# A change to a kernel

A Trainium2 kernel in Tile for eight cores. Each change is traced through the code before it is run; then its result is given, and at the end why.

## The reference

~~~python
import numpy as np
import jax
import jax.numpy as jnp
def _softmax(x, axis=-1):
    return jax.nn.softmax(x, axis=axis)
def _gelu(x):
    return jax.nn.gelu(x, approximate=True)
def _silu(x):
    return jax.nn.silu(x)
def _sigmoid(x):
    return jax.nn.sigmoid(x)
def _layernorm(x, axis=-1, eps=1e-05):
    m = jnp.mean(x, axis=axis, keepdims=True)
    v = jnp.var(x, axis=axis, keepdims=True)
    return (x - m) / jnp.sqrt(v + eps)
def _scatter_add(tgt, idx, src, axis=0):
    return tgt.at[idx].add(src)
def _segment_sum(src, seg, n):
    return jax.ops.segment_sum(src, seg, n)
kernel_name = 'mk_recurrent_d1_jaxref_r8_89405d'
def setup_float32(seed: int=0):
    np.random.seed(seed)
    _w = jnp.asarray
    def _L0_attn_setup():
        import jax, jax.numpy as jnp
        import numpy as np
        D = 128
        H = 16
        DH = D // H
        key = jax.random.key(0)
        ks = jax.random.split(key, 7)
        s = 0.02
        return {'z': jax.random.normal(ks[0], (8, 128, D), dtype=jnp.float32), 'ln_w': jnp.ones((D,), dtype=jnp.float32), 'ln_b': jnp.zeros((D,), dtype=jnp.float32), 'W_qkv': jax.random.normal(ks[1], (D, 3 * D), dtype=jnp.float32) * s, 'b_qkv': jnp.zeros((3 * D,), dtype=jnp.float32), 'W_proj': jax.random.normal(ks[2], (D, D), dtype=jnp.float32) * s, 'b_proj': jnp.zeros((D,), dtype=jnp.float32)}
    _L0_attn_in = _L0_attn_setup()
    def _L0_ffn_setup():
        import jax, jax.numpy as jnp
        import numpy as np
        from jax import lax
        D = 128
        H = 512
        E = 8
        TOPK = 2
        key = jax.random.key(0)
        ks = jax.random.split(key, 7)
        s = 0.02
        return {'x': jax.random.normal(ks[0], (2, 256, D), dtype=jnp.float32), 'W1': jax.random.normal(ks[1], (E, D, H), dtype=jnp.float32) * s, 'b1': jnp.zeros((E, H), dtype=jnp.float32), 'W2': jax.random.normal(ks[2], (E, H, D), dtype=jnp.float32) * s, 'b2': jnp.zeros((E, D), dtype=jnp.float32), 'Wr': jax.random.normal(ks[3], (D, E), dtype=jnp.float32) * s, 'br': jnp.zeros((E,), dtype=jnp.float32)}
    _L0_ffn_in = _L0_ffn_setup()
    _d = {'L0_attn_z': _L0_attn_in['z'], 'L0_attn_ln_w': _L0_attn_in['ln_w'], 'L0_attn_ln_b': _L0_attn_in['ln_b'], 'L0_attn_W_qkv': _L0_attn_in['W_qkv'], 'L0_attn_b_qkv': _L0_attn_in['b_qkv'], 'L0_attn_W_proj': _L0_attn_in['W_proj'], 'L0_attn_b_proj': _L0_attn_in['b_proj'], 'L0_ffn_W1': _L0_ffn_in['W1'], 'L0_ffn_b1': _L0_ffn_in['b1'], 'L0_ffn_W2': _L0_ffn_in['W2'], 'L0_ffn_b2': _L0_ffn_in['b2'], 'L0_ffn_Wr': _L0_ffn_in['Wr'], 'L0_ffn_br': _L0_ffn_in['br']}
    _x0 = _d['L0_attn_z']
    _d['L0_attn_z'] = jax.random.normal(jax.random.fold_in(jax.random.key(0), 1), (4, 1024, 128), dtype=_x0.dtype)
    del _x0
    return _d
def reference_float32(L0_attn_z, L0_attn_ln_w, L0_attn_ln_b, L0_attn_W_qkv, L0_attn_b_qkv, L0_attn_W_proj, L0_attn_b_proj, L0_ffn_W1, L0_ffn_b1, L0_ffn_W2, L0_ffn_b2, L0_ffn_Wr, L0_ffn_br):
    def _L0_attn_ref(z, ln_w, ln_b, W_qkv, b_qkv, W_proj, b_proj):
        import jax, jax.numpy as jnp
        import numpy as np
        D = 128
        H = 16
        DH = D // H
        b, n, d = z.shape
        mu = jnp.mean(z, axis=-1, keepdims=True)
        var = jnp.var(z, axis=-1, keepdims=True)
        zn = (z - mu) / jnp.sqrt(var + 1e-05) * ln_w + ln_b
        qkv = (zn @ W_qkv + b_qkv).reshape(b, n, 3, H, DH)
        q = qkv[:, :, 0].transpose(0, 2, 1, 3)
        k = qkv[:, :, 1].transpose(0, 2, 1, 3)
        v = qkv[:, :, 2].transpose(0, 2, 1, 3)
        scale = 1.0 / jnp.sqrt(jnp.asarray(DH, dtype=z.dtype))
        scores = jnp.einsum('bhqd,bhkd->bhqk', q, k) * scale
        attn = jax.nn.softmax(scores, axis=-1)
        msa = jnp.einsum('bhqk,bhkd->bhqd', attn, v)
        msa_cat = msa.transpose(0, 2, 1, 3).reshape(b, n, d)
        out = msa_cat @ W_proj + b_proj
        return z + out
    def _L0_ffn_ref(x, W1, b1, W2, b2, Wr, br):
        import jax, jax.numpy as jnp
        import numpy as np
        from jax import lax
        D = 128
        H = 512
        E = 8
        TOPK = 2
        B, S, _ = x.shape
        xf = x.reshape(-1, D)
        logits = xf @ Wr + br
        topv, _ = lax.top_k(logits, TOPK)
        thresh = topv[:, TOPK - 1:TOPK]
        masked = jnp.where(logits >= thresh, logits, -jnp.inf)
        weights = jax.nn.softmax(masked, axis=-1)
        h = jax.nn.gelu(jnp.einsum('td,edh->eth', xf, W1) + b1[:, None, :], approximate=False)
        expert_out = jnp.einsum('eth,ehd->etd', h, W2) + b2[:, None, :]
        out = jnp.einsum('etd,te->td', expert_out, weights)
        return out.reshape(B, S, D)
    x = L0_attn_z
    xn = _layernorm(x, axis=-1)
    s = _L0_attn_ref(xn, L0_attn_ln_w, L0_attn_ln_b, L0_attn_W_qkv, L0_attn_b_qkv, L0_attn_W_proj, L0_attn_b_proj)
    g = _silu(_L0_ffn_ref(xn, L0_ffn_W1, L0_ffn_b1, L0_ffn_W2, L0_ffn_b2, L0_ffn_Wr, L0_ffn_br))
    x = x + s * g
    return x
_drawn_inputs = setup_float32
def setup_float32(seed=0):
    import zlib
    import numpy as np
    out = dict(_drawn_inputs(seed))
    spreads = {'L0_attn_ln_w': (1.0, 0.6),
     'L0_attn_ln_b': (0.0, 0.8),
     'L0_attn_b_qkv': (0.0, 0.8),
     'L0_attn_b_proj': (0.0, 0.8),
     'L0_ffn_b1': (0.0, 0.8),
     'L0_ffn_b2': (0.0, 0.1),
     'L0_ffn_br': (0.0, 0.1)}
    factors = {'L0_attn_W_qkv': 8.0, 'L0_attn_W_proj': 8.0, 'L0_ffn_W1': 2.961, 'L0_ffn_W2': 2.671}
    for name, (base, spread) in spreads.items():
        noise = np.random.default_rng([zlib.crc32(name.encode()), seed]).standard_normal(out[name].shape)
        drawn = base * np.exp(spread * noise) if base else spread * noise
        out[name] = jnp.asarray(drawn.astype(out[name].dtype))
    for name, factor in factors.items():
        out[name] = (out[name] * factor).astype(out[name].dtype)
    return out
def setup_inputs():
    return {k: jnp.asarray(v).astype(jnp.bfloat16) for k, v in setup_float32(0).items()}
def reference(**inputs):
    out = reference_float32(**{k: v.astype(jnp.float32) for k, v in inputs.items()})
    return jax.tree.map(lambda v: v.astype(jnp.bfloat16), out)
~~~

## The kernel

This version passes the check below. Parts that the changes do not touch are left out, as marked.

~~~python
import math
from contextlib import ExitStack
import concourse.bass as bass
import concourse.tile as tile
from concourse import mybir
from concourse.libnrt import (
    PhysicalAddress,
    get_dma_mask_from_physical,
    logical_to_physical_core_id,
)
FP32 = mybir.dt.float32
BF16 = mybir.dt.bfloat16
I32 = mybir.dt.int32
I16 = mybir.dt.int16
# ... lines 15 to 17 left out
P = 128
D = 128
H = 16
DH = 8
E = 8
HID = 512
EPS = 1e-5
LOG2E = 1.4426950408889634
QSCALE = 128.0 * LOG2E / math.sqrt(DH)
EXP_SCALE = math.log(2.0) / 128.0
EXP_STEPS = (0, 43, 85)
EXP_W = (331 / 1024, 259.5 / 1024, 206 / 1024)
# ... lines 30 to 35 stand in the diff
    nc = tc.nc
    out = outs[0]
    z = ins["L0_attn_z"]
    ET = mybir.EngineType
    pid = nc.sync.partition_id()
    half = nc.sync.snap(pid % 2)
    off_own = half * 512
    off_oth = 512 - half * 512
    ctx = ExitStack()
    order_ctx = ExitStack()
# ... lines 46 to 57 stand in the diff
    w1 = const.tile([P, E, HID], BF16, name="w1")
    w2 = const.tile([P, E, 4, D], BF16, name="w2")
    wqkv = const.tile([P, 3 * D], BF16, name="wqkv")
    wp = const.tile([P, D], BF16, name="wp")
    wr = const.tile([P, E], BF16, name="wr")
    b2 = const.tile([E, D], BF16, name="b2")
# ... lines 64 to 66 left out
    bqk = const.tile([1, 2 * D], BF16, name="bqk")
    bpb = const.tile([P, D], BF16, name="bpb")
    brb = const.tile([P, E], BF16, name="brb")
    W1 = ins["L0_ffn_W1"]
    W2 = ins["L0_ffn_W2"]
    row = lambda ap: ap.rearrange("(o c) -> o c", o=1)
    col = lambda ap: ap.rearrange("(p o) -> p o", o=1)
    nc.sync.dma_start(out=xall[:, 0:4, :], in_=z[0, bass.ds(off_own, 512), :].rearrange("(p n) d -> p n d", n=4))
    nc.sync.dma_start(out=xall[:, 4:8, :], in_=z[0, bass.ds(off_oth, 512), :].rearrange("(p n) d -> p n d", n=4))
    def load_w1(eng, e0, e1):
        eng.dma_start(out=w1raw[:, e0:e1, :], in_=W1[e0:e1].rearrange("e d h -> d e h"))
        eng.dma_start(out=w1last[0:127, e0:e1, :],
                      in_=W1[e0:e1, 127, :].rearrange("(o e) h -> o e h", o=1).broadcast_to([127, e1 - e0, HID]))
    def load_w2(eng, e0, e1):
        eng.dma_start(out=w2[:, e0:e1], in_=W2[e0:e1].rearrange("e (p c) d -> p e c d", c=4))
    nc.scalar.preload_act_table(ACT.Sqrt)
    nc.scalar.dma_start(out=wr[:], in_=ins["L0_ffn_Wr"][:, :])
    nc.scalar.dma_start(out=brb[:], in_=row(ins["L0_ffn_br"]).broadcast_to([P, E]))
    nc.scalar.dma_start(out=lnw[:], in_=col(ins["L0_attn_ln_w"]))
    nc.scalar.dma_start(out=lnb[:], in_=col(ins["L0_attn_ln_b"]))
    nc.scalar.dma_start(out=bqk[:], in_=row(ins["L0_attn_b_qkv"][0:2 * D]))
    load_w1(nc.sync, 0, 2)
    nc.sync.dma_start(out=w1[127:128], in_=ins["L0_ffn_b1"].rearrange("(o e) h -> o e h", o=1))
    nc.sync.dma_start(out=wqkv[:], in_=ins["L0_attn_W_qkv"][:, :])
# ... lines 91 to 99 left out
    def zeros(shape, name, eng=None):
# ... lines 101 to 104 left out
    warm = const.tile([P, 512], BF16, name="warm")
    nc.vector.memset(warm[:], 0.0)
    vaugs = [nc_v.rearrange("p (c h r) -> p c h r", c=8, h=H)
             for nc_v in [zeros([P, 8 * H * 32], "vaug0", nc.vector)]]
    ident = zeros([P, P], "ident")
    nc.gpsimd.affine_select(out=ident, in_=ident, compare_op=ALU.not_equal, fill=1.0,
                            base=0, pattern=[[-1, P]], channel_multiplier=1)
# ... lines 112 to 115 left out
    wqp = zeros([P, 256], "wqp").rearrange("p (t b r) -> p t b r", t=2, b=8)
    wkp = zeros([P, 256], "wkp").rearrange("p (t b r) -> p t b r", t=2, b=8)
# ... lines 118 to 124 left out
    sel = zeros([P, P], "sel")
# ... lines 126 to 129 left out
    qmask = const.tile([P, 4], FP32, name="qmask")
    nc.vector.tensor_add(qmask[:], blk[:, 0:4], blk[:, 4:8])
    sel18 = const.tile([P, 2, 9], BF16, name="sel18")
    idq = ident.rearrange("p (jj ci r) -> p jj ci r", jj=2, ci=2)
    nc.gpsimd.tensor_add(sel18[:], idq[:, :, 0, 0:9], idq[:, :, 1, 0:9])
    vaug = vaugs[0]
    for i in range(len(EXP_W)):
        vaugs.append(const.tile([P, 8, H, 9], BF16, name=f"vaug{i + 1}"))
    nc.gpsimd.memset(vaug[:, :, :, 8:9], 1.0)
    zp = const.tile([P, 8, D], BF16, name="zp")
    xnT = const.tile([P, 512], BF16, name="xnT")
    xT = const.tile([P, 512], BF16, name="xT")
    znT = const.tile([P, 1024], BF16, name="znT")
    lnw32 = const.tile([P, 2], FP32, name="lnw32")
    rst = const.tile([P, 2, 8], FP32, name="rst")
    mv = const.tile([P, 8, 2], FP32, name="mv")
    vv = const.tile([P, 2, 8], FP32, name="vv")
    mean = mv[:, :, 0]
    bn = const.tile([P, 8, 6], FP32, name="bn")
    sq = const.tile([P, 2, 4], FP32, name="sq")
    def stats(n0, n1):
        for n in range(n0, n1):
            nc.vector.bn_stats(out=bn[:, n, :], in_=xall[:, n, :])
    def aggr(n0, n1):
        for n in range(n0, n1):
            nc.vector.bn_aggr(out=mv[:, n, :], in_=bn[:, n, :])
        nc.vector.tensor_scalar(out=vv[:, 0, n0:n1], in0=mv[:, n0:n1, 1], scalar1=EPS, scalar2=None, op0=ALU.add)
        nc.vector.tensor_scalar(out=vv[:, 1, n0:n1], in0=mv[:, n0:n1, 1], scalar1=1.0 + EPS, scalar2=EPS * EPS,
                                op0=ALU.mult, op1=ALU.add)
    def w1_less_last(eng, e0, e1):
        eng.tensor_sub(w1[0:127, e0:e1, :], w1raw[0:127, e0:e1, :], w1last[0:127, e0:e1, :])
    def apply(n):
        nc.vector.tensor_scalar(out=zp[:, n, :], in0=xall[:, n, :], scalar1=mv[:, n, 0:1],
                                scalar2=rst[:, 1, n:n + 1], op0=ALU.subtract, op1=ALU.mult)
    def transpose4(src, n0):
        tp = psA.tile([P, 512], BF16, name="tp", tag="av")
        for n in range(4):
# ... lines 167 to 175 stand in the diff
    stats(0, 4)
    aggr(0, 4)
    nc.scalar.activation(sq[:], vv[:, :, 0:4], ACT.Sqrt)
    nc.scalar.preload_act_table(ACT.Gelu)
    stats(4, 6)
    nc.vector.reciprocal(rst[:, :, 0:4], sq[:])
    for n in range(4):
        nc.vector.tensor_scalar(
            out=xn[:, n, 0:127], in0=xall[:, n, 0:127], scalar1=mv[:, n, 0:1],
            scalar2=rst[:, 0, n:n + 1], op0=ALU.subtract, op1=ALU.mult)
    tp = psA.tile([P, 512], BF16, name="tp", tag="av")
    for n in range(4):
        nc.tensor.transpose(tp[:, n * P:(n + 1) * P], xn[:, n, :], ident)
    bcol = const.tile([P, 4], FP32, name="bcol")
# ... lines 190 to 194 left out
    yacc = const.tile([P, 4, D], FP32, name="yacc")
    qp = const.tile([P, 2, 4, 512], BF16, name="qp")
    kp = const.tile([P, 2, 1024], BF16, name="kp")
    w1v = w1[:].rearrange("p e (h c) -> p e c h", c=4)
    def zn_half(hf):
        tp = transpose4(zp, hf * 4)
        nc.vector.tensor_scalar(out=znT[:, hf * 512:(hf + 1) * 512], in0=tp[:], scalar1=lnw32[:, 0:1],
                                scalar2=lnw32[:, 1:2], op0=ALU.mult, op1=ALU.add)
    def router():
        nc.vector.tensor_copy(swr[:], rps[:, 4, :])
        yield
        per_tok = lambda ap: ap.broadcast_to([P, 4, E])
        per_exp = lambda t: t[:].rearrange("p (o e) -> p o e", o=1).broadcast_to([P, 4, E])
        nc.vector.tensor_mul(lg[:], per_exp(swr), per_tok(mv[:, 0:4, 0:1]))
# ... lines 209 to 243 left out
    def b2_term():
# ... lines 245 to 250 left out
        for n in range(4):
            nc.tensor.matmul(yps[:, n, :], lhsT=wT[:, n * P:(n + 1) * P], rhs=b2[:], start=(n == 0), stop=True,
                             skip_group_check=True)
# ... lines 254 to 256 left out
    def qk_bias():
        bcol_ps = psA.tile([P, 4], FP32, name="bcol_ps", tag="av")
        for i, (bp_) in enumerate((bqp, bkp)):
# ... lines 260 to 262 left out
        nc.vector.tensor_copy(bcol[:], bcol_ps[:])
    class Gelu:
        def __init__(self, e, cp, hts):
            self.e, self.cp, self.hts = e, cp, hts
            self.lag = 1
        def fill(self):
            self.ps = psS.tile([P, 1024], FP32, name="hp", tag="S")
            for ci in range(2):
                c = self.cp * 2 + ci
                sl = self.ps[:, ci * 512:(ci + 1) * 512]
                nc.tensor.matmul(sl, lhsT=w1v[:, self.e, c, :], rhs=xnT[:], start=True, stop=True)
        def act(self):
            ht = htp.tile([P, 1024], BF16, name="ht", tag="ht")
            nc.scalar.activation(ht[:], self.ps[:], ACT.Gelu)
            self.hts[self.cp] = ht
        def use(self):
            if self.cp == 0:
                return
            e, hts = self.e, self.hts
            yps = psA.tile([P, 4, D], FP32, name="yps", tag="av")
            for n in range(4):
                for c in range(4):
                    nc.tensor.matmul(yps[:, n, :],
                                     lhsT=hts[c // 2][:, (c % 2) * 512 + n * P:(c % 2) * 512 + (n + 1) * P],
                                     rhs=w2[:, e, c, :], start=(n == 0 and c == 0), stop=(c == 3),
                                     skip_group_check=True)
            yw = ywp.tile([P, 4, D], FP32, name="yw", tag="yw") if e else yacc
            nc.vector.tensor_mul(yw[:], yps[:], wts[:, :, e:e + 1].broadcast_to([P, 4, D]))
            if e:
# ... lines 292 to 386 stand in the diff
            start = key not in att.av
            if start:
                att.av[key] = psA.tile([P, 2, 256], FP32, name="av", tag="av")
                att.left[key] = 8
            av = att.av[key]
            for t, (v, p) in enumerate(self.terms):
                for jj in range(2):
                    h = self.t * 8 + jj * 4 + self.i
                    for ci in range(2):
                        r = 32 * (jj * 2 + ci)
# ... lines 397 to 414 stand in the diff
                    for hp in range(2):
                        nc.tensor.matmul(self.ps[:, n, head(g, hp):head(g, hp) + 5:4, :],
                                         lhsT=self.att.ot[:, g, hp, n * P:(n + 1) * P],
# ... lines 418 to 425 stand in the diff
            n0 = self.qb * 2
            nc.vector.reciprocal(rd[:, n0:n0 + 2, :], self.ps[:, :, :, 8])
            self.on = work.tile([P, 2, D], BF16, name="on", tag="on")
            for n in range(2):
                nc.vector.tensor_tensor(out=self.on[:, n].rearrange("p (h r) -> p h r", h=H), in0=self.ps[:, n, :, 0:8],
                                        in1=rd[:, n0 + n].rearrange("p (h o) -> p h o", o=1).broadcast_to([P, H, 8]),
                                        op=ALU.mult)
        def use(self):
            pass
        def turn(self):
            self.tp = psA.tile([P, 256], BF16, name="tp", tag="av")
# ... lines 437 to 446 stand in the diff
                                 stop=True, skip_group_check=True)
        def combine(self):
            tmp = work.tile([P, 2, D], FP32, name="tmp", tag="tmp")
# ... lines 450 to 485 stand in the diff
    nm = const.tile([P, 4], FP32, name="nm")
    mine = const.tile([P, 4, D], BF16, name="mine")
    def make_crow():
# ... lines 489 to 505 stand in the diff
    att = Att(qp, rden)
    gelus = [Gelu(e, cp, hts) for e, hts in enumerate([{} for _ in range(E)]) for cp in range(2)]
    def setup():
        nc.gpsimd.tensor_copy(wqp[:, :, :, 0:8], wqkv[:, 0:128].rearrange("p (t b r) -> p t b r", t=2, b=8))
        nc.gpsimd.tensor_copy(wkp[:, :, :, 0:8], wqkv[:, 128:256].rearrange("p (t b r) -> p t b r", t=2, b=8))
# ... lines 511 to 514 left out
    nc.scalar.copy(xT[:], tpx[:])
    rps = psA.tile([P, 5, E], FP32, name="rps", tag="av")
# ... lines 517 to 521 left out
    after = nc.vector.tensor_copy(xnT[:], tp[:])
    aggr(4, 8)
    w1_less_last(nc.vector, 1, 2)
    pow_ = nc.gpsimd.tensor_tensor(out=rst[:, 1, 4:8], in0=vv[:, 1, 4:8], in1=mhalf[:], op=ALU.pow)
    setup()
    fill_ins = [lambda: w1_less_last(nc.vector, 2, 3)]
    fill_ins += [lambda n=n: apply(n) for n in range(4)]
    fill_ins += [lambda: nc.vector.tensor_copy(lnw32[:, 0:1], lnw[:]), lambda: nc.vector.tensor_copy(lnw32[:, 1:2], lnb[:])]
    fill_ins += [lambda n=n: apply(n) for n in range(4, 7)]
    fill_ins += [lambda: zn_half(0), lambda: apply(7), qk_bias, lambda: w1_less_last(nc.vector, 3, 4), lambda: zn_half(1)]
# ... lines 532 to 538 stand in the diff
            fill_ins.pop(0)()
# ... lines 540 to 565 stand in the diff
    nc.vector.tensor_scalar(out=ok[:], in0=rsmall, scalar1=1.0 / DEN_HI, scalar2=None, op0=ALU.is_ge)
    nc.vector.scalar_tensor_tensor(out=ok[:], in0=rsmall, scalar=1.0 / DEN_LO, in1=ok[:], op0=ALU.is_le, op1=ALU.mult)
    nc.vector.tensor_reduce(out=nbadp[:], in_=ok[:], axis=AX.X, op=ALU.min)
    badb = const.tile([P, 1], BF16, name="badb")
    nc.vector.tensor_scalar(out=badb[:], in0=nbadp[:], scalar1=-1.0, scalar2=1.0, op0=ALU.mult, op1=ALU.add)
    bps = psS.tile([1, 1], FP32, name="bps", tag="S")
    nc.tensor.matmul(bps[:], lhsT=badb[:], rhs=onesb[:, 0:1], start=True, stop=True)
    s1.combine()
    badi = const.tile([1, 1], I32, name="badi")
    nc.vector.tensor_copy(badi[:], bps[:])
    nbad = nc.values_load(badi[:], engines=[ET.PE, ET.Activation, ET.DVE], min_val=0, max_val=P)
    with tc.If(nbad != 0):
        smax = const.tile([P, 4, 2, P], BF16, name="smax")
        qm = const.tile([P, 2, 4, 512], BF16, name="qm")
        rden2 = const.tile([P, 4, H], FP32, name="rden2")
        noshift = const.tile([P, 1], FP32, name="noshift")
        nc.vector.memset(smax[:], 0.0)
        shr = psA.tile([P, 1], FP32, name="shr", tag="av")
        nc.tensor.matmul(shr[:], lhsT=sel, rhs=onesb[:, 0:1], start=True, stop=True)
        nc.vector.tensor_scalar(out=noshift[:], in0=shr[:], scalar1=0.0, scalar2=None, op0=ALU.is_equal)
        nc.vector.tensor_scalar(out=qm[:].rearrange("p t i c -> p (t i c)"), in0=qp[:].rearrange("p t i c -> p (t i c)"),
                                scalar1=noshift[:, 0:1], scalar2=None, op0=ALU.mult)
        for n in range(4):
            for t in range(2):
                for b in range(8):
                    r = b // 4 * 64
                    sp = psS.tile([P, 1024], FP32, name="sp", tag="S")
                    for i in range(2):
                        nc.tensor.matmul(sp[:, i * 512:(i + 1) * 512], lhsT=qm[r:r + 64, t, b % 4, n * P:(n + 1) * P],
                                         rhs=kp[r:r + 64, t, i * 512:(i + 1) * 512], start=True, stop=True)
                    mx = work.tile([P, 1], FP32, name="mx", tag="mx")
                    nc.vector.tensor_reduce(out=mx[:], in_=sp[:], axis=AX.X, op=ALU.max)
                    nc.vector.tensor_scalar(out=smax[:, n, t, 16 * b + 8:16 * b + 9], in0=mx[:], scalar1=-1.0,
                                            scalar2=None, op0=ALU.mult)
        for t in range(2):
            tp = psA.tile([P, 512], BF16, name="tp", tag="av")
            for n in range(4):
                nc.tensor.transpose(tp[:, n * P:(n + 1) * P], smax[:, n, t, :], ident)
            for i in range(4):
                nc.vector.scalar_tensor_tensor(out=qm[:, t, i, :], in0=tp[:], scalar=qmask[:, i:i + 1], in1=qm[:, t, i, :],
# ... lines 606 to 617 stand in the diff
        for arm in tc.SwitchCoreId([ET.Pool], n=256):
            r = arm.logical % 8
            phys = logical_to_physical_core_id(arm.logical - r, arm.node_id_4, trn_type="TRN2")
            pa = PhysicalAddress.from_phys(phys)
# ... lines 622 to 639 left out
    ctx.close()
~~~

## The check

Each version is built for the chip and then run in the instruction-level simulator with its race detector on. The run must end, and the outputs must be finite and agree with the reference within bounds. A version can fail by a data race, a semaphore race, a deadlock, NaN or inf, wrong values, a read of memory that it has not written, or a refusal by the build. The simulator fills memory that was never written with NaN and refuses most reads of bytes that still belong to an earlier tile. Tile gives a tile its slot at its first write; tiles of one tag take their slots in the order in which the code first writes them, while other ready work may be reordered; a deadlock over slots is found when the kernel is built.

## Change 1, to the kernel above

~~~diff
--- before.py
+++ after.py
@@ -30,6 +30,170 @@
 EXP_BIAS = 127 * 128
 DEN_LO = 1e-30
 DEN_HI = 1e33
+def plan(prm, pool_from=10.0, njobs=64):
+    ACT, DVH, FILL, HALF, USE, SW = 0.904, 0.6, 0.262, 0.131, 0.131, 0.109
+    NE = njobs // 8
+    t = {"pe": 0.0, "act": 0.0, "dve": 0.0, "pool": pool_from}
+    ev = []
+    afree, dfree = [0.0, 0.0], [0.0, 0.0]
+    nxt = 0
+    dj, dh = None, 0
+    ready, use_cnt, used, seen = [], 0, {}, set()
+    alloc, avfree, ot, extra = [], {}, {}, {}
+    dq = []
+    mode = "f"
+    summed = summed2 = False
+    def on(e, start, dur, what):
+        s = max(t[e], start)
+        t[e] = s + dur
+        ev.append((s, len(ev), e, what))
+        return s + dur
+    def flush(limit):
+        while dq:
+            dq.sort(key=lambda x: x[0])
+            if max(t["dve"], dq[0][0]) >= limit:
+                break
+            r, d, w, after = dq.pop(0)
+            after(on("dve", r, d, w))
+    def av_ok(g):
+        if g in alloc:
+            return True
+        if alloc and alloc[-1] != g - 1:
+            return False
+        return len(alloc) < 2 or avfree.get(alloc[-2], 1e9) <= now
+    while use_cnt < njobs:
+        now = t["pe"]
+        flush(now)
+        ready.sort(key=lambda r: r[2])
+        cand = [r for r in ready if r[0] <= now and av_ok(r[2] // 8)
+                and (r[1] == 0 or (r[2] // 8, r[2] % 2) in used)]
+        fills = []
+        ia = min(range(2), key=lambda i: afree[i])
+        idv = min(range(2), key=lambda i: dfree[i])
+        if dj is not None:
+            if dfree[idv] <= now:
+                fills.append((t["dve"], "d"))
+        elif nxt < njobs - prm["tail"] and dfree[idv] <= now:
+            k = nxt
+            dveload = t["dve"] + sum(x[1] for x in dq)
+            if (k // 8, k % 2) in seen and dveload - now < prm["dslack"]:
+                fills.append((t["dve"] + 0.0, "d"))
+        if nxt < njobs and afree[ia] <= now:
+            fills.append((t["act"] - prm["abias"], "a"))
+        if not summed and all(ot.get(g, 1e9) <= now for g in range(4)) and dfree[idv] <= now and dj is None:
+            fills.append((now + 0.3, "s"))
+        fills.sort()
+        urgent = fills and fills[0][0] - now < prm["urg"]
+        do = None
+        if mode == "u":
+            do = "use" if cand and not urgent else ("fill" if fills else ("use" if cand else None))
+        else:
+            if fills:
+                do = "fill"
+            elif cand:
+                nf = min([x for x in afree + dfree if x > now] or [1e9])
+                if len(cand) >= prm["batch"] or nf - now > prm["wait"]:
+                    do = "use"
+        if do is None:
+            if not summed2 and nxt == njobs and dj is None and ot.get(NE - 2, 1e9) <= now:
+                do = "sum2"
+            elif extra.get("turn", 1e9) <= now:
+                do = "turn"
+            elif extra.get("proj", 1e9) <= now:
+                do = "proj"
+        if do == "fill":
+            kind = fills[0][1]
+            sw = SW if mode == "u" else 0
+            mode = "f"
+            if kind == "a":
+                k = nxt
+                nxt += 1
+                seen.add((k // 8, k % 2))
+                e = on("pe", now, FILL + sw, ("fill", k, ia))
+                a = on("act", e + 0.2, ACT, ("act", k))
+                afree[ia] = a + 0.1
+                ready.append([a + 0.1, 0, k, 1])
+            elif kind == "d":
+                if dj is None:
+                    dj, dh = nxt, 0
+                    nxt += 1
+                e = on("pe", now, HALF + sw, ("half", dj, dh, idv))
+                flush(max(t["dve"], e + 0.2))
+                d = on("dve", e + 0.2, DVH, ("dve", dj, dh))
+                dfree[idv] = d + 0.1
+                dh += 1
+                if dh == 2:
+                    k = dj
+                    dj = None
+                    done = []
+                    cell = {"n": 0, "t": 0}
+                    def fin(x, k=k, cell=cell):
+                        cell["n"] += 1
+                        cell["t"] = max(cell["t"], x)
+                        if cell["n"] == 2:
+                            ready.append([cell["t"] + 0.1, 1, k, 3])
+                    for i in (2, 1):
+                        p = max(t["pool"], d + 0.155) + 1.003
+                        if p - d < prm["plim"] and (i == 2 or prm["both"]):
+                            fin(on("pool", d + 0.155, 1.003, ("copy", k, i)))
+                        else:
+                            dq.append((d, 0.335, ("copy", k, i), fin))
+            else:
+                e = on("pe", now, 0.8 + sw, ("sum", idv))
+                summed = True
+                def after(x, idv=idv):
+                    dfree[idv] = x + 0.1
+                    extra["turn"] = x + 0.1
+                dfree[idv] = 1e9
+                dq.append((e + 0.2, 0.67, ("sumact",), after))
+        elif do == "use":
+            r = cand[0]
+            ready.remove(r)
+            k, g = r[2], r[2] // 8
+            if g not in alloc:
+                alloc.append(g)
+            sw = SW if mode != "u" else 0
+            mode = "u"
+            e = on("pe", now, USE * r[3] + sw, ("use", k))
+            used[(g, k % 2)] = 1
+            used[g] = used.get(g, 0) + 1
+            use_cnt += 1
+            if used[g] == 8 and g != NE - 1:
+                def after(x, g=g):
+                    avfree[g] = x + 0.1
+                    ot[g] = x + 0.1
+                dq.append((e + 0.2, 0.6, ("av", g), after))
+        elif do == "sum2":
+            summed2 = True
+            mode = "f"
+            on("pe", now, 0.6, ("sum2", idv))
+        elif do == "turn":
+            extra.pop("turn")
+            mode = "f"
+            e = on("pe", now, 0.25, ("turn",))
+            dq.append((e + 0.2, 0.36, ("onT",), lambda x: extra.__setitem__("proj", x + 0.1)))
+        elif do == "proj":
+            extra.pop("proj")
+            mode = "f"
+            e = on("pe", now, 0.25, ("proj",))
+            dq.append((e + 0.2, 0.75, ("combine",), lambda x: None))
+        else:
+            times = [r[0] for r in ready] + afree + dfree + list(avfree.values()) + list(ot.values()) + list(extra.values())
+            times += [t["dve"]]
+            times = [x for x in times if now < x < 1e8]
+            if dq:
+                times.append(max(t["dve"], min(x[0] for x in dq)) + 1e-3)
+                times = [x for x in times if x > now]
+            if not times:
+                flush(1e9)
+                raise RuntimeError(("stuck", now, nxt, use_cnt, dj))
+            t["pe"] = min(times)
+            flush(t["pe"] + 1e-6)
+    flush(1e9)
+    return sorted(ev)
+POOL_FROM = 14.0
+GATE_AT = 5.0
+PLAN = dict(batch=3, urg=0.2, wait=0.4, dslack=1.8, abias=0.3, plim=2.5, both=1, tail=4)
 def input_shard_spec():
     return {"L0_attn_z": (("core_a", "core_b"), None, None)}
 def kernel(tc, ins, outs):
@@ -46,12 +210,19 @@
     order_ctx.enter_context(tc.manual_schedule(engines={ET.PE, ET.Activation, ET.DVE, ET.Pool}))
     const = ctx.enter_context(tc.tile_pool(name="const", bufs=1))
     work = ctx.enter_context(tc.tile_pool(name="work", bufs=2))
-    ptp = ctx.enter_context(tc.tile_pool(name="ptp", bufs=6))
-    utp = ctx.enter_context(tc.tile_pool(name="utp", bufs=4))
+    ptp = ctx.enter_context(tc.tile_pool(name="ptp", bufs=9))
+    utp = ctx.enter_context(tc.tile_pool(name="utp", bufs=6))
     ywp = ctx.enter_context(tc.tile_pool(name="ywp", bufs=4))
     htp = ctx.enter_context(tc.tile_pool(name="htp", bufs=10))
-    psS = ctx.enter_context(tc.tile_pool(name="psS", bufs=3, space=bass.MemoryType.PSUM))
+    psS = ctx.enter_context(tc.tile_pool(name="psS", bufs=2, space=bass.MemoryType.PSUM))
+    psH = ctx.enter_context(tc.tile_pool(name="psH", bufs=1, space=bass.MemoryType.PSUM))
     psA = ctx.enter_context(tc.tile_pool(name="psA", bufs=2, space=bass.MemoryType.PSUM))
+    hh = psH.tile([P, 2, 512], FP32, name="hh", tag="H")
+    hslot = hh[:].rearrange("p j (s c) -> p j s c", s=2)
+    bank = [0]
+    def next_bank():
+        bank[0] ^= 1
+        return hh[:, bank[0], :]
     xall = const.tile([P, 8, D], BF16, name="xall")
     w1raw = const.tile([P, E, HID], BF16, name="w1raw")
     w1last = const.tile([P, E, HID], BF16, name="w1last")
@@ -167,9 +338,9 @@
             nc.tensor.transpose(tp[:, n * P:(n + 1) * P], src[:, n0 + n, :], ident)
         return tp
     def warm_up(n):
-        ps = psS.tile([P, 512], FP32, name="wps", tag="S")
+        ps = next_bank()
         for _ in range(n):
-            nc.tensor.matmul(ps[:], lhsT=warm[:, 0:P], rhs=warm[:], start=True, stop=True)
+            nc.tensor.matmul(ps, lhsT=warm[:, 0:P], rhs=warm[:], start=True, stop=True)
     warm_up(8)
     tpx = transpose4(xall, 0)
     warm_up(8)
@@ -292,95 +463,80 @@
                 nc.gpsimd.tensor_add(yacc[:], yacc[:], yw[:])
             if e == 1:
                 b2_term()
-    class KJob:
-        def __init__(self, g):
-            self.g = g
-        def fill(self):
-            self.ps = psS.tile([P, 1024], FP32, name="kps", tag="S")
-            for i in range(2):
-                nc.tensor.matmul(self.ps[:, i * 512:(i + 1) * 512], lhsT=wkp[:, self.g].rearrange("p b r -> p (b r)"),
-                                 rhs=znT[:, i * 512:(i + 1) * 512], start=True, stop=True)
-        def act(self):
-            nc.vector.tensor_scalar(out=kp[:, self.g, :], in0=self.ps[:], scalar1=bcol[:, 2 + self.g:3 + self.g],
+    def k_job(t):
+        for i in range(2):
+            ps = next_bank()
+            nc.tensor.matmul(ps, lhsT=wkp[:, t].rearrange("p b r -> p (b r)"), rhs=znT[:, i * 512:(i + 1) * 512],
+                             start=True, stop=True)
+            nc.vector.tensor_scalar(out=kp[:, t, i * 512:(i + 1) * 512], in0=ps, scalar1=bcol[:, 2 + t:3 + t],
                                     scalar2=None, op0=ALU.add)
-        def use(self):
-            pass
-    class QJob:
-        def fill(self):
-            self.ps = psS.tile([P, 1024], FP32, name="qps", tag="S")
-            for t in range(2):
-                nc.tensor.matmul(self.ps[:, t * 512:(t + 1) * 512], lhsT=wqp[:, t].rearrange("p b r -> p (b r)"),
-                                 rhs=znT[:, 0:512], start=True, stop=False, skip_group_check=True)
-        def act(self):
-            self.qs = []
-            for t in range(2):
-                qs = work.tile([P, 512], BF16, name="qs", tag="qs")
-                nc.scalar.activation(qs[:], self.ps[:, t * 512:(t + 1) * 512], ACT.Square, bias=bcol[:, t:t + 1])
-                self.qs.append(qs)
-        def post(self):
-            for t in range(2):
-                sl = self.ps[:, t * 512:(t + 1) * 512]
-                nc.tensor.matmul(sl, lhsT=sel, rhs=self.qs[t][:], start=False, stop=True, skip_group_check=True)
-                qf = work.tile([P, 512], BF16, name="qf", tag="qf")
-                nc.vector.tensor_scalar(out=qf[:], in0=sl, scalar1=bcol[:, t:t + 1], scalar2=QSCALE,
-                                        op0=ALU.add, op1=ALU.mult)
-                for i in range(4):
-                    (nc.gpsimd if i % 2 else nc.vector).tensor_scalar(
-                        out=qp[:, t, i, :], in0=qf[:], scalar1=qmask[:, i:i + 1], scalar2=1.0, op0=ALU.mult,
-                        op1=ALU.mult)
-        def use(self):
-            pass
-    class VJob:
-        def fill(self):
-            self.ps = psS.tile([P, 1024], FP32, name="vps", tag="S")
-            for c in range(8):
-                nc.tensor.matmul(self.ps[:, c * P:(c + 1) * P], lhsT=znT[:, c * P:(c + 1) * P],
-                                 rhs=wqkv[:, 256:384], start=(c % 4 == 0), stop=True, skip_group_check=True)
-        def act(self):
-            nc.vector.tensor_copy(vaug[:, :, :, 0:8], self.ps[:].rearrange("p (c h r) -> p c h r", c=8, h=H))
-            for i, w in enumerate(EXP_W):
-                nc.gpsimd.tensor_scalar(out=vaugs[i + 1][:], in0=vaug[:, :, :, 0:9], scalar1=w, scalar2=1.0,
+    def q_job(t):
+        ps = next_bank()
+        nc.tensor.matmul(ps, lhsT=wqp[:, t].rearrange("p b r -> p (b r)"), rhs=znT[:, 0:512], start=True, stop=False,
+                         skip_group_check=True)
+        qs = work.tile([P, 512], BF16, name="qs", tag="qs")
+        nc.scalar.activation(qs[:], ps, ACT.Square, bias=bcol[:, t:t + 1])
+        nc.tensor.matmul(ps, lhsT=sel, rhs=qs[:], start=False, stop=True, skip_group_check=True)
+        qf = work.tile([P, 512], BF16, name="qf", tag="qf")
+        nc.vector.tensor_scalar(out=qf[:], in0=ps, scalar1=bcol[:, t:t + 1], scalar2=QSCALE, op0=ALU.add, op1=ALU.mult)
+        for i in range(4):
+            (nc.gpsimd if i % 2 else nc.vector).tensor_scalar(
+                out=qp[:, t, i, :], in0=qf[:], scalar1=qmask[:, i:i + 1], scalar2=1.0, op0=ALU.mult, op1=ALU.mult)
+    def v_job(i):
+        ps = next_bank()
+        for c in range(4):
+            nc.tensor.matmul(ps[:, c * P:(c + 1) * P], lhsT=znT[:, (4 * i + c) * P:(4 * i + c + 1) * P],
+                             rhs=wqkv[:, 256:384], start=(c == 0), stop=True, skip_group_check=True)
+        nc.vector.tensor_copy(vaug[:, 4 * i:4 * i + 4, :, 0:8], ps.rearrange("p (c h r) -> p c h r", c=4, h=H))
+        if i == 1:
+            for n, w in enumerate(EXP_W):
+                nc.gpsimd.tensor_scalar(out=vaugs[n + 1][:], in0=vaug[:, :, :, 0:9], scalar1=w, scalar2=1.0,
                                         op0=ALU.mult, op1=ALU.mult)
-        def use(self):
-            pass
     class Att:
         def __init__(self, qt, rden):
             self.qt, self.rden = qt, rden
             self.av = {}
             self.left = {}
             self.ot = const.tile([P, 4, 2, 256], BF16, name="ot", tag="ot")
-        def jobs(self, qb, on_dve=()):
-            return [ExpJob(self, qb, g, cp, hp, (g * 8 + cp * 2 + hp) in on_dve)
-                    for g in range(4) for cp in range(4) for hp in range(2)]
+        def jobs(self, qb):
+            return [ExpJob(self, qb, g, cp, hp) for g in range(4) for cp in range(4) for hp in range(2)]
     def head(g, hp):
         return g // 2 * 8 + g % 2 * 2 + hp
     class ExpJob:
-        def __init__(self, att, qb, g, cp, hp, dve):
-            self.att, self.qb, self.g, self.cp, self.hp, self.dve = att, qb, g, cp, hp, dve
-            self.lag = 3 if dve else 0
+        def __init__(self, att, qb, g, cp, hp):
+            self.att, self.qb, self.g, self.cp, self.hp = att, qb, g, cp, hp
             self.t, self.i = g // 2, g % 2 * 2 + hp
+        def scores(self, out, ci):
+            c = self.cp * 2 + ci
+            for jj in range(2):
+                r = 64 * jj
+                nc.tensor.matmul(out(jj), lhsT=kp[r:r + 64, self.t, c * P:(c + 1) * P],
+                                 rhs=self.att.qt[r:r + 64, self.t, self.i, self.qb * 256:(self.qb + 1) * 256],
+                                 start=True, stop=True)
         def fill(self):
             self.ps = psS.tile([P, 2, 2, 256], FP32, name="S", tag="S")
             for ci in range(2):
-                c = self.cp * 2 + ci
-                for jj in range(2):
-                    r = 64 * jj
-                    nc.tensor.matmul(self.ps[:, jj, ci, :], lhsT=kp[r:r + 64, self.t, c * P:(c + 1) * P],
-                                     rhs=self.att.qt[r:r + 64, self.t, self.i, self.qb * 256:(self.qb + 1) * 256],
-                                     start=True, stop=True)
+                self.scores(lambda jj: self.ps[:, jj, ci, :], ci)
         def act(self):
-            if self.dve:
-                u = utp.tile([P, 3, 2, 2, 256], I16, name="u", tag="u")
-                nc.vector.tensor_scalar(out=u[:, 0], in0=self.ps[:], scalar1=EXP_BIAS, scalar2=0.0, op0=ALU.add,
-                                        op1=ALU.max)
-                for i in range(1, 3):
-                    nc.vector.tensor_scalar(out=u[:, i], in0=u[:, 0], scalar1=float(EXP_STEPS[i]), scalar2=None,
-                                            op0=ALU.add)
-                self.terms = [(vaugs[i + 1][:], u[:, i].bitcast(BF16)) for i in range(3)]
+            pt = ptp.tile([P, 2, 2, 256], BF16, name="pt", tag="pt")
+            nc.scalar.activation(pt[:], self.ps[:], ACT.Exp, scale=EXP_SCALE)
+            self.terms = [(vaug, pt)]
+        def half(self, ci, slot):
+            self.ph = hslot[:, :, slot, :]
+            self.scores(lambda jj: self.ph[:, jj, :], ci)
+        def dve(self, ci):
+            if ci == 0:
+                self.u = utp.tile([P, 3, 2, 2, 256], I16, name="u", tag="u")
+                self.terms = [(vaugs[i + 1][:], self.u[:, i].bitcast(BF16)) for i in range(3)]
+            nc.vector.tensor_scalar(out=self.u[:, 0, :, ci], in0=self.ph, scalar1=EXP_BIAS, scalar2=0.0, op0=ALU.add,
+                                    op1=ALU.max)
+        def copy(self, i, engine):
+            if engine == "pool":
+                nc.gpsimd.tensor_scalar(out=self.u[:, i], in0=self.u[:, 0], scalar1=1.0, scalar2=float(EXP_STEPS[i]),
+                                        op0=ALU.mult, op1=ALU.add)
             else:
-                pt = ptp.tile([P, 2, 2, 256], BF16, name="pt", tag="pt")
-                nc.scalar.activation(pt[:], self.ps[:], ACT.Exp, scale=EXP_SCALE)
-                self.terms = [(vaug, pt)]
+                nc.vector.tensor_scalar(out=self.u[:, i], in0=self.u[:, 0], scalar1=float(EXP_STEPS[i]), scalar2=None,
+                                        op0=ALU.add)
         def use(self):
             att, cp, hp, g = self.att, self.cp, self.hp, self.g
             key = (self.qb, g)
@@ -397,18 +553,20 @@
                         nc.tensor.matmul(av[r:r + v.shape[-1], hp, :], lhsT=v[:, cp * 2 + ci, h, :], rhs=p[:, jj, ci, :],
                                          start=(start and t == 0), stop=True, skip_group_check=True)
             att.left[key] -= 1
-            if att.left[key] == 0:
-                if self.qb == 1 and g == 3:
-                    nc.scalar.copy(att.ot[:, g, 0], av[:, 0])
-                    nc.vector.tensor_copy(att.ot[:, g, 1], av[:, 1])
-                else:
-                    nc.vector.tensor_copy(att.ot[:, g], av[:])
+        def out(self):
+            att, g, av = self.att, self.g, self.att.av[self.qb, self.g]
+            assert att.left[self.qb, g] == 0
+            if self.qb == 1 and g == 3:
+                nc.scalar.copy(att.ot[:, g, 0], av[:, 0])
+                nc.vector.tensor_copy(att.ot[:, g, 1], av[:, 1])
+            else:
+                nc.vector.tensor_copy(att.ot[:, g], av[:])
     class SumJob:
         def __init__(self, att, qb):
             self.att, self.qb = att, qb
             self.started = False
-        def alloc(self):
-            self.ps = psS.tile([P, 2, H, 9], FP32, name="os", tag="S")
+        def alloc(self, slot):
+            self.ps = hslot[:, :, slot, 0:H * 9].rearrange("p n (h r) -> p n h r", h=H)
         def sums(self, gs):
             for n in range(2):
                 for g in gs:
@@ -418,8 +576,8 @@
                                          rhs=sel18[:].rearrange("p h r -> p (h r)"), start=not self.started, stop=True,
                                          skip_group_check=True)
                         self.started = True
-        def fill(self):
-            self.alloc()
+        def fill(self, slot):
+            self.alloc(slot)
             self.sums(range(4))
         def act(self):
             rd = self.att.rden
@@ -437,10 +595,11 @@
             self.onT = work.tile([P, 256], BF16, name="onT", tag="onT")
             for n in range(2):
                 nc.tensor.transpose(self.tp[:, n * P:(n + 1) * P], self.on[:, n, :], ident)
-        def project(self, eng):
+        def back(self, eng):
             for n in range(2):
                 sl = slice(n * P, (n + 1) * P)
                 (nc.scalar.copy if eng == "act" else nc.vector.tensor_copy)(self.onT[:, sl], self.tp[:, sl])
+        def project(self):
             self.fps = psA.tile([P, 2, D], FP32, name="fps", tag="av")
             for n in range(2):
                 nc.tensor.matmul(self.fps[:, n, :], lhsT=self.onT[:, n * P:(n + 1) * P], rhs=wp[:], start=(n == 0),
@@ -450,36 +609,6 @@
             s = slice(self.qb * 2, self.qb * 2 + 2)
             nc.vector.tensor_mul(tmp[:], self.fps[:], gate[:, s])
             nc.vector.tensor_add(mine[:, s], tmp[:], base[:, s])
-    def run(jobs, filled=0):
-        n = len(jobs)
-        late = []
-        for k in range(filled, min(3, n)):
-            jobs[k].fill()
-        for k in range(0, n + 6, 2):
-            for m in (k, k + 1):
-                if m < n:
-                    jobs[m].act()
-                    late.append((m + getattr(jobs[m], "lag", 0), jobs[m]))
-            for m in (k, k + 1):
-                if m < n and hasattr(jobs[m], "post"):
-                    jobs[m].post()
-                if m + 3 < n:
-                    jobs[m + 3].fill()
-            for m, job in sorted((x for x in late if x[0] <= k), key=lambda x: getattr(x[1], "lag", 0)):
-                job.use()
-            late = [x for x in late if x[0] > k]
-        assert not late
-    class Do:
-        def __init__(self, *fns, early=False):
-            self.fns, self.early = fns, early
-        def fill(self):
-            pass
-        def act(self):
-            for f in self.fns if self.early else ():
-                f()
-        def use(self):
-            for f in () if self.early else self.fns:
-                f()
     crow = const.tile([P, D], FP32, name="crow")
     gate = const.tile([P, 4, D], FP32, name="gate")
     base = const.tile([P, 4, D], FP32, name="base")
@@ -489,17 +618,17 @@
         cps = psA.tile([P, D], FP32, name="cps", tag="av")
         nc.tensor.matmul(cps[:], lhsT=bv[:].broadcast_to([P, P]), rhs=wp[:], start=True, stop=True)
         nc.vector.tensor_add(crow[:], cps[:], bpb[:])
+    def make_base():
+        nc.vector.scalar_tensor_tensor(out=nm[:], in0=mv[:, 0:4, 0], scalar=-1.0, in1=rst[:, 0, 0:4], op0=ALU.mult,
+                                       op1=ALU.mult)
+        for n in range(4):
+            nc.gpsimd.tensor_scalar(out=base[:, n, :], in0=xall[:, n, :], scalar1=rst[:, 0, n:n + 1],
+                                    scalar2=nm[:, n:n + 1], op0=ALU.mult, op1=ALU.add)
+        nc.gpsimd.tensor_add(base[:], base[:], crow[:].rearrange("p (o d) -> p o d", o=1).broadcast_to([P, 4, D]))
     def make_gate():
         nc.scalar.activation(gate[:], yacc[:], ACT.Tanh, scale=0.5)
         nc.gpsimd.tensor_scalar(out=gate[:], in0=gate[:], scalar1=0.5, scalar2=0.5, op0=ALU.mult, op1=ALU.add)
-        ins = nc.gpsimd.tensor_mul(gate[:], gate[:], yacc[:])
-        nc.vector.scalar_tensor_tensor(out=nm[:], in0=mv[:, 0:4, 0], scalar=-1.0, in1=rst[:, 0, 0:4], op0=ALU.mult,
-                                       op1=ALU.mult)
-        with tc.issue_after(ins.ins):
-            for n in range(4):
-                nc.gpsimd.tensor_scalar(out=base[:, n, :], in0=xall[:, n, :], scalar1=rst[:, 0, n:n + 1],
-                                        scalar2=nm[:, n:n + 1], op0=ALU.mult, op1=ALU.add)
-        nc.gpsimd.tensor_add(base[:], base[:], crow[:].rearrange("p (o d) -> p o d", o=1).broadcast_to([P, 4, D]))
+        nc.gpsimd.tensor_mul(gate[:], gate[:], yacc[:])
         nc.gpsimd.tensor_mul(base[:], base[:], gate[:])
         nc.gpsimd.tensor_add(base[:], base[:], xall[:, 0:4, :])
     rden = const.tile([P, 4, H], FP32, name="rden")
@@ -532,7 +661,6 @@
     order_ctx.close()
     gelus[0].fill()
     gelus[1].fill()
-    gelus[2].fill()
     order_ctx.enter_context(tc.manual_schedule(engines={ET.DVE}))
     for _ in router():
         if fill_ins:
@@ -540,26 +668,54 @@
     for f in fill_ins:
         f()
     order_ctx.close()
-    order = [gelus[0], gelus[1], gelus[2], gelus[3], gelus[4], VJob(), gelus[5], KJob(0), gelus[6], gelus[7], QJob(),
-             gelus[8], gelus[9], gelus[10], KJob(1), gelus[11], gelus[12], gelus[13], gelus[14], gelus[15],
-             Do(make_crow)]
-    on_dve = [k for k in range(32) if k % 10 in (2, 5, 8)]
-    e0 = att.jobs(0, on_dve)
-    e1 = att.jobs(1, on_dve)
+    sides = {1: [lambda: v_job(0)], 2: [lambda: v_job(1)], 3: [lambda: k_job(0)], 5: [lambda: q_job(0)], 7: [lambda: k_job(1)],
+             9: [lambda: q_job(1)]}
+    for k, job in enumerate(gelus):
+        job.act()
+        if k + 2 < len(gelus):
+            gelus[k + 2].fill()
+        for f in sides.get(k, ()):
+            f()
+        if k % 2 == 0 and k:
+            gelus[k - 1].use()
+    make_crow()
+    gelus[-1].use()
     s0 = SumJob(att, 0)
     s1 = SumJob(att, 1)
-    exps = e0[:3] + [Do(make_gate)] + e0[3:]
-    exps += e1[:8] + [s0] + e1[8:11] + [Do(s0.turn)] + e1[11:14] + [Do(lambda: s0.project("dve"))]
-    exps += e1[14:15] + [Do(s0.combine)] + e1[15:30] + [Do(s1.alloc, lambda: s1.sums(range(3)))] + e1[30:]
-    run(order, filled=3)
+    jobs = att.jobs(0) + att.jobs(1)
     pe_ctx = ExitStack()
-    pe_ctx.enter_context(tc.manual_schedule(engines={ET.PE}))
-    run(exps)
+    pe_ctx.enter_context(tc.manual_schedule(engines={ET.PE, ET.Activation, ET.DVE, ET.Pool}))
+    make_base()
+    gated = False
+    for start, _, engine, (kind, *a) in plan(PLAN, POOL_FROM):
+        if start > GATE_AT and not gated:
+            make_gate()
+            gated = True
+        if kind in ("fill", "act", "use"):
+            getattr(jobs[a[0]], kind)()
+        elif kind == "half":
+            jobs[a[0]].half(*a[1:])
+        elif kind == "dve":
+            jobs[a[0]].dve(a[1])
+        elif kind == "copy":
+            jobs[a[0]].copy(a[1], engine)
+        elif kind == "av":
+            jobs[a[0] * 8].out()
+        elif kind == "sum":
+            s0.fill(a[0])
+        elif kind == "sum2":
+            s1.alloc(a[0])
+            s1.sums(range(3))
+        else:
+            {"sumact": s0.act, "turn": s0.turn, "onT": lambda: s0.back("dve"), "proj": s0.project,
+             "combine": s0.combine}[kind]()
+    jobs[-1].out()
     pe_ctx.close()
     s1.sums([3])
     s1.act()
     s1.turn()
-    s1.project("act")
+    s1.back("act")
+    s1.project()
     ok = const.tile([P, 4 * H], FP32, name="ok")
     rsmall = rden[:].rearrange("p n h -> p (n h)")
     nbadp = const.tile([P, 1], FP32, name="nbadp")
@@ -606,12 +762,18 @@
                                                op0=ALU.mult, op1=ALU.add)
         att2 = Att(qm, rden2)
         for qb in range(2):
-            run(att2.jobs(qb))
+            for job in att2.jobs(qb):
+                job.fill()
+                job.act()
+                job.use()
+                if att2.left[qb, job.g] == 0:
+                    job.out()
             s2 = SumJob(att2, qb)
-            s2.fill()
+            s2.fill(0)
             s2.act()
             s2.turn()
-            s2.project("dve")
+            s2.back("dve")
+            s2.project()
             s2.combine()
     every = [const.tile([P, 7, 2, D], BF16, name=f"every{i}") for i in range(2)]
     with tc.collective(replica_groups=[list(range(8))], shared_outs=[e[:] for e in every], sems=2) as cc:
~~~

### Trace

1. The diff, in order.
 - `plan()`: a timing model that returns sorted events.
 - Pools: `ptp` 6 to 9, `utp` 4 to 6, `psS` 3 to 2, new `psH` with `hh` [P,2,512] FP32, views `hslot` and `next_bank`.
 - `warm_up` moves to `hh`.
 - `KJob`, `QJob`, `VJob` become functions that take one bank of `hh` at a time.
 - `ExpJob` gains `half`, `dve`, `copy`; `out()` splits from `use()`.
 - `SumJob` moves from tag "S" into `hslot`.
 - `project` splits into `back` and `project`; `run` and `Do` go.
 - `make_base` leaves `make_gate`.
 - The gelu loop uses two S tiles.
 - Attention is emitted from `plan` with four engines in manual order.
 - The fallback uses plain calls.

2. Space. An S tile is 2*2*256*4 = 4096 B, two banks. `psS` 2x2 + `hh` 2 + `psA` 2x1 = 8 banks, exactly what PSUM has. In SBUF, `pt` is 2 KiB and `u` is 6 KiB, so growth is 6 + 12 = 18 KiB. The large printed tiles are the w1 trio 24, w2 8, vaugs about 15, ht 20, yw 8, pt 18, u 36, qp/qm 16, kp 4, ot 4 and every 7 KiB. With the smaller ones they remain below about 208 KiB.

3. Are PE writes and DVE reads in one bank of `hh` a collision? Slot 0 is columns 0..255 of both banks and slot 1 is columns 256..511, so `half(2,1,1)` writes the banks that `dve(2,0)` reads. `hh` is one tile, and the framework orders any same-bank pair of two engines within a tensor. This costs time only. Row tiles: jj=0 (rows 0..63) always goes to bank 0 and jj=1 to bank 1, so two different 64-row tiles never share a bank.

4. `SumJob` and the written bits. `start=not self.started` is true once, for n=0. Formerly `ps` was 1152 B in one bank; now n=1 lies in bank 1, which gets no start. Does n=1 add to old scores? The Trainium skill's PSUM page states that a start clears the bits of the whole 2 KiB bank, and that a matmul without it overwrites where the bit is clear. Each `half` uses `start=True`, so after the last one, in slot X, only X's 256 columns are set in bank 1. `plan` passes `idv`, the slot with the smallest `dfree`. DVE events are serial, so X has the larger value and `idv` is the other slot, whose bits are clear. For `sum2`, jobs below 60 can still use halves after `sum`, and those again clear bank 1; the same minimum picks the slot not last written. Later `sums([3])` writes other heads, with no half in between. The values hold.

5. The fallback calls `s2.fill(0)` twice. For qb=1, bank 1's columns were set by qb=0, and the intervening scores go to S tiles, so n=1 would add to the old sums. This is a genuine fault, but it runs only when `nbad != 0`, that is with a denominator outside 1e-30..1e33. Scores of a few tens with the shift through `sel` do not suggest that for these inputs.

6. Side jobs. `v_job(0)` fills four 128-column pieces with a start on c=0; its copy writes `vaug[:, 0:4]`, and `v_job(1)` writes 4:8 before Pool scales all eight. `q_job` squares the first matmul on ScalarE, then adds through `sel` with `start=False` in the same bank, so tracked reads and writes order it. `k_job` fills both halves of `kp`. All `kp`, `qp` and `vaugs` bytes precede attention.

7. Gelu loop. fill 0,1; k=0: act 0, fill 2; k=1: act 1, fill 3; k=2: act 2, fill 4, use 1; k=14: act 14, use 13; then act 15 and the final use. Every fill follows the act two before it, so two S slots suffice.

8. First trips of `plan`: fill 0 at 0.000..0.262, act 0.462..1.366; fill 1 at 0.262, act 1.366..2.270; half(2,0,0) at 0.524, dve 0.855..1.455; half(2,1,1) at 0.655, dve 1.455..2.055. Pool begins at 14, so 15.003-2.055 exceeds `plim` 2.5 and both copies go to DVE at 2.055 and 2.390; job 2 is ready at 2.825. Every consumer starts after its producer, so sorting keeps definition before use. `u[:, 0, :, ci]` and `ph` are both [P,2,256]; Pool's `copy` touches only SBUF.

9. Slots of `u` and `pt`. `plan` does not count them. A DVE job is admitted only while modelled DVE work is under 1.8 ahead, and its copies add about 2.2 on Pool. At roughly 1.2 to 1.9 per job that leaves about three or four live against six. ACT results become ready 0.1 after each act and are used in batches, against nine slots. No excess is visible.

10. Slots of "av". Two exist, and `av_ok` allows two open groups. `turn` and `project` first-write `tp` and `fps` in the same tag, and `plan` does not count them. If groups 4 and 5 were both open at `turn`, PE would wait for a slot whose last uses stand behind it: a deadlock. `turn` occurs only with PE otherwise idle, after `ot[3]`, `sum` (0.8) and `sumact` (0.67); a lagging DVE job of group 4 can overlap group 5's ACT jobs. Whether it does at that instant depends on dozens of events; the printed text permits it without forcing it.

11. `att.ot` is reused by both query halves: `av` of group 4 overwrites g=0, which `sum` reads. No rule in `plan` puts `sum` first. It becomes eligible when group 3 is out, no half job is open and a slot is free, whereas the `av` of group 4 needs its own lagging DVE jobs and eight uses. `sum` is expected first by a few units, again through timing rather than a guard.

12. Tail. `jobs[a[0]*8].out()` maps group 4 to qb=1, g=0, and the assert holds because `av` starts 0.2 after the eighth use. The last group is left to `jobs[-1].out()`, before `s1.sums([3])`. `make_base` has `crow`; `make_gate` follows all `yacc` sums and precedes `s0.combine`.

13. Weighing. No certain fault is met on the main path. The "av" slots at `turn`/`project` are the leading risk (deadlock), then the `sum` versus `av` order (wrong values). The riskiest new access that closes is n=1 of the sums, closed by `idv = min(range(2), key=lambda i: dfree[i])`. A pass is forecast narrowly.

Verdict before the run: it passes the check (chance of passing: 57 in 100).

### Result

The version gave wrong values.

~~~text
AssertionError: relative error 2.680566e-01 > 2e-2
assert 0.2680565814286421 < 0.02
~~~

## Trying a fix

The message gives relative error 2.680566e-01 against the bound 2e-2. `half` stores its view in `self.ph`, one name per job, and `dve` reads that name when its own event is emitted. By step 8's times, `half(2,0,0)` is emitted at 0.524, `half(2,1,1)` at 0.655 and `dve(2,0)` only at 0.855. So `self.ph` already names slot 1, and `dve(2,0)` fills `u[:, 0, :, 0]` from the scores of ci=1. Job 2 then weights the first chunk's values with the second chunk's exponentials; other DVE jobs with this order do the same. The change's line `self.ph = hslot[:, :, slot, :]` set it off. The view has to be kept per ci, which leaves the plan alone. The change's single start in `sums` has a related gap, step 5: bank 1 needs its own start, so `started` is kept per n.

~~~diff
--- before.py
+++ after.py
@@ -507,4 +507,5 @@
             self.att, self.qb, self.g, self.cp, self.hp = att, qb, g, cp, hp
             self.t, self.i = g // 2, g % 2 * 2 + hp
+            self.ph = {}
         def scores(self, out, ci):
             c = self.cp * 2 + ci
@@ -523,11 +524,11 @@
             self.terms = [(vaug, pt)]
         def half(self, ci, slot):
-            self.ph = hslot[:, :, slot, :]
-            self.scores(lambda jj: self.ph[:, jj, :], ci)
+            self.ph[ci] = hslot[:, :, slot, :]
+            self.scores(lambda jj: self.ph[ci][:, jj, :], ci)
         def dve(self, ci):
             if ci == 0:
                 self.u = utp.tile([P, 3, 2, 2, 256], I16, name="u", tag="u")
                 self.terms = [(vaugs[i + 1][:], self.u[:, i].bitcast(BF16)) for i in range(3)]
-            nc.vector.tensor_scalar(out=self.u[:, 0, :, ci], in0=self.ph, scalar1=EXP_BIAS, scalar2=0.0, op0=ALU.add,
+            nc.vector.tensor_scalar(out=self.u[:, 0, :, ci], in0=self.ph[ci], scalar1=EXP_BIAS, scalar2=0.0, op0=ALU.add,
                                     op1=ALU.max)
         def copy(self, i, engine):
@@ -565,5 +566,5 @@
         def __init__(self, att, qb):
             self.att, self.qb = att, qb
-            self.started = False
+            self.started = set()
         def alloc(self, slot):
             self.ps = hslot[:, :, slot, 0:H * 9].rearrange("p n (h r) -> p n h r", h=H)
@@ -574,7 +575,7 @@
                         nc.tensor.matmul(self.ps[:, n, head(g, hp):head(g, hp) + 5:4, :],
                                          lhsT=self.att.ot[:, g, hp, n * P:(n + 1) * P],
-                                         rhs=sel18[:].rearrange("p h r -> p (h r)"), start=not self.started, stop=True,
+                                         rhs=sel18[:].rearrange("p h r -> p (h r)"), start=n not in self.started, stop=True,
                                          skip_group_check=True)
-                        self.started = True
+                        self.started.add(n)
         def fill(self, slot):
             self.alloc(slot)
~~~

Each `dve` now reads the slot that its own `half` wrote, and `dfree` keeps that slot from being refilled earlier. The new start for n=1 clears only written bits, and halves never accumulate, so no live score or sum is lost. No tile is added and the order of instructions stays, so the slots that built once should build again. What remains is the unguarded order of `sum` and group 4's `av` on `att.ot`, which this error may have hidden. A pass is likely. Chance of passing: 86 in 100.

The patched version passed the check.

The pass bears out the view kept per ci: it cures the fault, adds no order and gives up none of the change. The patched version was not run on a chip. The two corrections ran together, so the pass alone does not separate them. The overwrite of `self.ph` follows from the printed code and step 8's times, while the start kept per n is not proven needed on the path that ran. "The change's single start in `sums`" is inexact: `start=not self.started` stood before, and the change spread the tile over two banks.

## Why change 1 failed

An instruction reads the operand its attribute names at emission, here in the order of `sorted(ev)`. Dependency tracking orders that operand and cannot know another was meant, so a chip would err too. Before the change one `fill` and one `act` per job shared `self.ps`.

For the sums, the PSUM page's rule decides: without a start a matmul adds where the bit is set. Formerly both n shared one bank.

The trace in hindsight. Step 8 went wrong. Its own times show the two halves before the first DVE event, yet it concluded "Every consumer starts after its producer, so sorting keeps definition before use". That does not ask whether a second definition replaces the first. Step 3 likewise took `dve(2,0)` to read slot 0, though its finding on the banks holds, since each slot lies in both. The printed name without `ci`, beside those times, was enough to show the overwrite. Step 13's "No certain fault is met on the main path" was therefore false.

Step 8's second copy at 2.390 and its ready time of 2.825 are wrong too, without bearing on the fault: `plan` puts half(4,0,0) at 1.728, the flush before its DVE event releases only the first copy at 2.055, dve(4,0) takes 2.390, and the second copy of job 2 comes later.

Step 5's fault is real in the code, in the fallback's second `s2.fill(0)`; the patched version removes it, but whether any run entered the fallback is not shown. Step 4's argument for `sum2` rests on a later half clearing bank 1, which was not run by hand.

Of the risks in steps 10 and 11, the failing version had already been built, so its slots did not deadlock. The order of `sum` and group 4's `av` is left as it was by the patch, and the pass shows no harm from it.

To carry over. When one producer call is split into several that a schedule interleaves, list the emission order and check which value each attribute shared between the calls holds at the moment its consumer is emitted. When an accumulation tile is moved so that it spans two PSUM banks, check in each bank that the first matmul which must overwrite either carries a start or finds its written bits already clear.
